# A change to a kernel

A Trainium2 kernel in raw Bass. Each change is traced through the code before it is run; then its result is given, and at the end why.

## The inputs

The reference program's inputs, by name, type and shape:

~~~text
x: float32 [1250, 512]
src: int32 [41250]
dst: int32 [41250]
edge_attr_8: float32 [41250, 8]
L0_gnn_ln_g: float32 [512]
L0_gnn_ln_b: float32 [512]
L0_gnn_Wq: float32 [512, 512]
L0_gnn_bq: float32 [512]
L0_gnn_Wk: float32 [512, 512]
L0_gnn_bk: float32 [512]
L0_gnn_Wv: float32 [512, 512]
L0_gnn_bv: float32 [512]
L0_gnn_W1: float32 [512, 512]
L0_gnn_b1: float32 [512]
L0_gnn_W2: float32 [512, 512]
L0_gnn_b2: float32 [512]
L0_mix_Wq: float32 [512, 512]
L0_mix_bq: float32 [512]
L0_mix_Wk: float32 [512, 512]
L0_mix_bk: float32 [512]
L0_mix_Wv: float32 [512, 512]
L0_mix_bv: float32 [512]
L0_mix_Wp: float32 [512, 512]
L0_mix_bp: float32 [512]
~~~

## The kernel

This version passes the check below. Parts that the changes do not touch are left out, as marked.

~~~python
import concourse.bass as bass
from concourse import mybir
from contextlib import ExitStack
F32 = mybir.dt.float32
BF16 = mybir.dt.bfloat16
I32 = mybir.dt.int32
U32 = mybir.dt.uint32
ALU = mybir.AluOpType
ACT = mybir.ActivationFunctionType
AX = mybir.AxisListType
N, D, H = 1250, 512, 8
HD = D // H
E = 41250
P = 125
NT = N // P
T = E // P
KC = D // 128
LO = 114
HI = -(-N // LO)
CAT = LO + HI
ROW = 2 + H
G = 3
SG = 15
NG = T // G
NS = T // SG
HV = HD + 1
BIG = 3.0e38
RNE = 12582912.0
RNE256 = RNE * 256
SCALE = HD ** -0.5
EPS = 1e-5
ZC = 1000
ZR = 10
ZD = N * N * H // (P * ZC * ZR)
class Count:
    def __init__(self, eng, sem):
        self.eng, self.sem, self.n, self.adds = eng, sem, 0, 0
    def inc(self, instruction):
        instruction.then_inc(self.sem, 1)
        self.n = self.n + 1
        self.adds += 1
    def link(self, instruction):
        self.inc(instruction)
        self.eng.wait_ge(self.sem, self.n)
def steps(eng, total, unroll, head=None, tail=0, chains=()):
    head = unroll if head is None else head
    passes = (total - head - tail) // unroll
    assert passes > 0 and head + passes * unroll + tail == total
    def run(step):
        for s in range(head):
            if s == head - unroll:
                at = [(c.n, c.adds) for c in chains]
            step(s, s % unroll)
        per = [c.adds - a[1] for c, a in zip(chains, at)]
        start = [(c.n, c.adds) for c in chains]
        with eng.Fori(0, passes) as i:
            for c, a, p in zip(chains, start, per):
                c.n = i * p + a[0]
            for j in range(unroll):
                step(i * unroll + (head + j), (head + j) % unroll)
            assert [c.adds - a[1] for c, a in zip(chains, start)] == per
        for c, a, p in zip(chains, start, per):
            c.n = a[0] + passes * p
        for s in range(total - tail, total):
            step(s, s % unroll)
    return run
def past(s, n):
    return s >= n if isinstance(s, int) else True
def gps_layer(nc, x, src, dst, w_edge, ln_g, ln_b, Wq, bq, Wk, bk, Wv, bv, W1, b1, W2, b2,
              mWq, mbq, mWk, mbk, mWv, mbv, mWp, mbp, out, dbg=None):
    ctx = ExitStack()
    with ctx:
        ctx.enter_context(nc.allow_non_contiguous_dma(reason="columns of biases; rows of edges"))
        def sb(name, shape, dt=F32):
            return ctx.enter_context(nc.sbuf_tensor(name, shape, dt))
        def sem(name):
            return ctx.enter_context(nc.semaphore(name))
        def dram(name, shape):
            return nc.dram_tensor(name, shape, F32).ap()
# ... lines 80 to 82 left out
        XN = sb("XN", [P, NT, D])
        V1 = sb("V1", [P, NT, H, HV])
        W = [sb(f"W{i}", [128, KC, D]) for i in range(3)]
        KQ = sb("KQ", [128, 10000])
        XR = sb("XR", [128, 15600])
        ident = sb("ident", [128, 128])
# ... lines 89 to 95 left out
        cols = sb("cols", [128, 6, KC])
        qbias = sb("qbias", [128, KC])
        minus1 = sb("minus1", [128, 1])
        eps_c = sb("eps_c", [128, 1])
# ... lines 100 to 107 left out
        sel = sb("sel", [P, G, HI])
# ... lines 109 to 111 left out
        mv = sb("mv", [P, 2])
        rstd = sb("rstd", [P, 2])
        ta = [sb(f"ta{i}", [P, D]) for i in range(2)]
        tb = [sb(f"tb{i}", [128, KC, 128]) for i in range(2)]
# ... lines 116 to 120 left out
        KT = KQ[:, 0:5000].rearrange("p (k n) -> p k n", k=KC)
        QT = KQ[:, 5000:10000].rearrange("p (k n) -> p k n", k=KC)
        QM = KT
        hist = XR[0:CAT, 0:HI * T].rearrange("p (h t) -> p h t", h=HI)
        hist_flat = XR[0:LO, 0:HI * T]
        cum = XR[0:LO, 3640:3640 + HI * T + 1]
        baseA = XR[0:CAT, 8192:8192 + HI * T // 2].bitcast(BF16).rearrange("p (h t) -> p h t", h=HI)
        baseB = XR[0:CAT, 10010:10010 + HI * T // 2].bitcast(BF16).rearrange("p (h t) -> p h t", h=HI)
        qz = [XR[:, 8200 + 1000 * i:9200 + 1000 * i].rearrange("p (k b n) -> p k b n", k=KC, b=2) for i in range(2)]
        stage = [XR[0:P, 4096 * i:4096 * i + 4096] for i in range(2)]
        rows = XR[0:P, 0:T * ROW].rearrange("p (t c) -> p t c", c=ROW)
        Z0 = T * ROW
# ... lines 133 to 143 left out
        PT = [KQ[0:P, 0:10000].rearrange("p (t o h) -> p t o h", t=NT, h=H),
              XR[0:P, 0:10000].rearrange("p (t o h) -> p t o h", t=NT, h=H)]
        def kq(i, shape):
            a = KQ[0:shape[0], 5000 + 520 * i:5000 + 520 * i + 512]
            return a
# ... lines 149 to 156 left out
        bank = [ctx.enter_context(nc.psum_tensor(f"bank{i}", [128, 512], F32)) for i in range(8)]
        s_ldE, s_ldW, s_ldx, s_ldb, s_ldwm, s_ldwp, s_ldw12, s_ldbm = (sem(n) for n in (
            "edges_loaded", "weights_loaded", "x_loaded", "biases_loaded", "mix_weights_loaded",
            "proj_loaded", "w12_loaded", "mix_biases_loaded"))
        s_ldb2 = sem("b2_loaded")
        s_const = sem("consts_ready")
        s_zero = sem("zeroed")
        s_d = sem("dve_chain")
# ... lines 165 to 175 left out
        s_catT = sem("catT_ready")
        s_eq = sem("equal_ready")
        s_rank = sem("rank_ready")
        s_bse = sem("base_gathered")
        s_pos = sem("pos_ready")
        s_xh = sem("normed")
        s_xhT = sem("normed_transposed")
        s_x2 = sem("x2T_ready")
        s_qk = sem("qkv_ready")
        s_qe = sem("q_evacuated")
        s_ve = sem("kv_evacuated")
        s_qs = sem("q_staged")
        s_sc = sem("score_bank_ready")
        s_sa = sem("score_even_evacuated")
        s_sd = sem("score_odd_evacuated")
# ... lines 191 to 233 left out
        s_sq = sem("sqrt_ready")
        s_var = sem("var_ready")
        s_out = sem("out_stored")
        block = ctx.enter_context(nc.Block())
        wv = lambda a: a.rearrange("(k p) n -> p k n", p=128)
# ... lines 239 to 251 left out
            def feed_a(g, half):
                if past(g, 2):
                    sp.wait_ge(s_Adone[half], (g + (-half)) * (8 * SG))
                sp.dma_start(payr[half][:, :, 2:ROW], w_tiles[:, bass.ds(g * SG, SG), :]).then_inc(s_feed[half], 16)
                sp.wait_ge(s_pos, (g + 1) * (SG // G))
                sp.dma_start(payr[half][:, :, 0:2], od[:, bass.ds(g * SG, SG), :]).then_inc(s_feed[half], 16)
                sp.dma_start(idxr[half][:, :], pos[:, bass.ds(g * SG, SG)]).then_inc(s_feed[half], 16)
# ... lines 259 to 268 left out
            def drain(half, g):
                sp.dma_start(score[:, bass.ds(g * SG, SG), :],
                             payr[half][:, :, :].rearrange("p t c -> p (t c)")[:, 0:SG * H].rearrange("p (t h) -> p t h", h=H)).then_inc(s_drain[half], 16)
            def feed_b(g, half):
                if past(g, 2):
                    sp.wait_ge(s_Bdone[half], (g + (-half)) * (8 * SG))
                    drain(half, g + (-2))
                sp.dma_start(idxr[half][:, :], idxB[:, bass.ds(g * SG, SG)]).then_inc(s_feedB[half], 16)
# ... lines 277 to 283 left out
            def feed_c(g, half):
                if past(g, 2):
                    sp.wait_ge(s_Cdone[half], (g + (-half)) * (8 * SG))
                sp.dma_start(payr[half][:, :, :].rearrange("p t c -> p (t c)")[:, 0:SG * H].rearrange("p (t h) -> p t h", h=H),
                             probs[:, bass.ds(g * SG, SG), :]).then_inc(s_feedC[half], 16)
                sp.dma_start(idxr[half][:, :], idxC[:, bass.ds(g * SG, SG)]).then_inc(s_feedC[half], 16)
# ... lines 290 to 293 left out
            def tail(c, half):
                if past(c, 2):
                    sp.wait_ge(s_pv, c + (-1))
                sp.dma_start(PT[half].rearrange("p t o h -> p t (o h)"), pt[:, :, bass.ds(c * (P * H), P * H)]).then_inc(s_ptl[half], 16)
                if past(c, 1):
                    sp.wait_ge(s_fin, c)
                sp.dma_start(tc[:, :], x[bass.ds(c * P, P), :]).then_inc(s_xrl, 16)
# ... lines 301 to 304 left out
        def _(pool):
            pool.memset(ident[:, :], 0.0).then_inc(s_const, 1)
            pool.memset(negtri[:, :], -2.0).then_inc(s_const, 1)
            pool.memset(tri[:, :], 1.0).then_inc(s_const, 1)
            pool.memset(zero[:, :], 0.0).then_inc(s_const, 1)
            pool.memset(ones[:, :], 1.0).then_inc(s_const, 1)
            pool.memset(minus1[:, :], -1.0).then_inc(s_const, 1)
            pool.memset(eps_c[:, :], EPS).then_inc(s_const, 1)
            pool.memset(V1[:, :, :, HD:HV], 1.0).then_inc(s_const, 1)
            pool.memset(halo[:, :, :], -1.0).then_inc(s_const, 1)
            pool.iota(iota_i[:, :], [[1, CAT]], base=0, channel_multiplier=0).then_inc(s_const, 1)
            pool.wait_ge(s_const, 10)
            pool.affine_select(out=ident[:, :], in_=ident[:, :], compare_op=ALU.not_equal, fill=1.0,
                               base=0, pattern=[[-1, 128]], channel_multiplier=1).then_inc(s_const, 1)
            pool.affine_select(out=negtri[:, :], in_=negtri[:, :], compare_op=ALU.is_ge, fill=0.0,
                               base=0, pattern=[[1, 128]], channel_multiplier=-1).then_inc(s_const, 1)
            pool.affine_select(out=tri[:, :], in_=tri[:, :], compare_op=ALU.is_gt, fill=0.0,
                               base=0, pattern=[[1, LO]], channel_multiplier=-1).then_inc(s_const, 1)
            pc = Count(pool, s_p)
            def wait_apart(semaphore, value):
                if value is not None:
                    pool.wait_ge(semaphore, value)
                if not (isinstance(pc.n, int) and pc.n == 0):
                    pool.wait_ge(s_p, pc.n)
                pc.inc(pool.tensor_tensor(out=idle[0:1, 0:1], in0=minus1[0:1, :], in1=minus1[0:1, :], op=ALU.add))
            def stream(feed, per, done, emit):
                def body(g, half):
                    wait_apart(feed[half], (g + (-half)) * (per // 2) + per)
                    emit(g, half, done[half])
                steps(pool, NS, 2, chains=(pc,))(body)
            def scatter_rows(g, half, done):
                for k in range(SG):
                    pool.indirect_dma_start(out=sorted_rows, out_offset=bass.IndirectOffsetOnAxis(ap=idxr[half][:, k:k + 1], axis=0),
                                            in_=payr[half][:, k, :], in_offset=None).then_inc(done, 16)
            stream(s_feed, 48, s_Adone, scatter_rows)
            for half in range(2):
                pool.wait_ge(s_st[half], 16 * 15)
            def gather_scores(g, half, done):
                wait_apart(s_drain[half], (g + (-half)) * 8 if past(g, 2) else None)
                ring = payr[half][:, :, :].rearrange("p t c -> p (t c)")
                for k in range(SG):
                    pool.indirect_dma_start(out=ring[:, k * H:(k + 1) * H], out_offset=None, in_=score_tab,
                                            in_offset=bass.IndirectOffsetOnAxis(ap=idxr[half][:, k:k + 1], axis=0)).then_inc(done, 16)
            stream(s_feedB, 16, s_Bdone, gather_scores)
            pool.wait_ge(s_zero, 16 * ZD)
            def insert_probs(g, half, done):
                ring = payr[half][:, :, :].rearrange("p t c -> p (t c)")
                for k in range(SG):
                    pool.indirect_dma_start(out=prob_tab, out_offset=bass.IndirectOffsetOnAxis(ap=idxr[half][:, k:k + 1], axis=0),
                                            in_=ring[:, k * H:(k + 1) * H], in_offset=None,
                                            bounds_check=N * N - 1, oob_is_err=False).then_inc(done, 16)
            stream(s_feedC, 32, s_Cdone, insert_probs)
        @block.scalar
        def _(act):
            ch = Count(act, s_a)
            act.wait_ge(s_const, 10)
            zt = prob_tab.rearrange("(p z) h -> p (z h)", p=P)
            for i in range(ZD):
                act.dma_start(zt[:, i * ZR * ZC:(i + 1) * ZR * ZC].rearrange("p (r z) -> p r z", z=ZC),
                              zero[:, :].unsqueeze(1).to_broadcast([P, ZR, ZC])).then_inc(s_zero, 16)
            def hist_evac(g, u):
                act.wait_ge(s_catH, g + 1)
                act.activation(hist[0:LO, :, bass.ds(g * G, G)].rearrange("p h t -> p t h"),
                               bank[u][0:LO, 0:G * HI].rearrange("p (t h) -> p t h", t=G), ACT.Copy).then_inc(s_hist, 1)
            act.wait_ge(s_d, 1)
            steps(act, NG, 4, head=6)(hist_evac)
            act.wait_ge(s_const, 10)
            def ranks(g, half):
                act.wait_ge(s_eq, g + 1)
                if past(g, 2):
                    act.wait_ge(s_pos, g + (-1))
                for k in range(G):
                    act.activation(relu_out[:, half * G + k, 0:P], bank[2 + half][0:P, k * 128:k * 128 + P], ACT.Relu,
                                   bias=minus1[0:P, :], accum_out=rank[half][:, k:k + 1]).then_inc(s_rank, 1)
            steps(act, NG, 2)(ranks)
            act.wait_ge(s_ldb, 16 * 7)
            ch.link(act.mul(qbias[:, :], cols[:, 2, :], SCALE))
            def qkv(t, half):
                for r in range(2):
                    act.wait_ge(s_var, t * 2 + (r + 1))
                    act.activation(rstd[:, r:r + 1], mv[:, 1:2], ACT.Sqrt, bias=eps_c[0:P, :]).then_inc(s_sq, 1)
                act.wait_ge(s_xhT, t + 1)
                if past(t, 2):
                    act.wait_ge(s_qk, t * 3 + (-3))
                for k in range(KC):
                    act.activation(tb[half][:, k, 0:P], bank[0][:, k * 128:k * 128 + P], ACT.Identity,
                                   bias=cols[:, 1, k:k + 1], scale=cols[:, 0, k:k + 1]).then_inc(s_x2, 1)
                act.wait_ge(s_qk, t * 3 + 1)
                for m in range(KC):
                    act.activation(QT[:, m, bass.ds(t * P, P)], bank[1][:, m * 128:m * 128 + P], ACT.Identity,
                                   bias=qbias[:, m:m + 1], scale=SCALE).then_inc(s_qe, 1)
            steps(act, NT, 2, chains=(ch,))(qkv)
            st = score_tab.rearrange("(o d) h -> o (d h)", d=N)
            DC = [(0, 512), (512, 512), (1024, N - 1024)]
            def scores(t, half):
                for c, (d0, dn) in enumerate(DC):
                    s = t * 3 + c
                    ring = (half * 3 + c) % 2
                    stg = stage[ring][:, 0:dn * H].rearrange("p (d h) -> p d h", h=H)
                    if past(t, 1) or c == 2:
                        act.wait_ge(s_st[ring], (t + (-half)) * 24 + 16 * ((half * 3 + c) // 2))
                    for h in range(0, H, 2):
                        act.wait_ge(s_sc, s * H + (h + 1))
                        act.activation(stg[:, :, h], bank[h][0:P, 0:dn], ACT.Copy).then_inc(s_sa, 1)
                    act.wait_ge(s_sa, s * 4 + 4)
                    act.wait_ge(s_sd, s * 4 + 4)
                    act.dma_start(st[bass.ds(t * P, P), d0 * H:(d0 + dn) * H], stage[ring][:, 0:dn * H]).then_inc(s_st[ring], 16)
            steps(act, NT, 2)(scores)
            for i, a in enumerate((mWq, mWk, mWv)):
                act.dma_start(W[i][:, :, :], wv(a)).then_inc(s_ldwm, 16)
            for i, a in enumerate((mbk, mbv, mbp)):
                act.dma_start(bias_row[i][:, :], a.partition_broadcast(P)).then_inc(s_ldbm, 16)
            def mix1(t, half):
                act.wait_ge(s_xsT, t + 1)
                if past(t, 2):
                    act.wait_ge(s_mp, t * 3 + (-3))
                act.activation(tb[half][:, :, 0:P], bank[0][:, :].rearrange("p (k n) -> p k n", k=KC)[:, :, 0:P], ACT.Copy).then_inc(s_xnT, 1)
                act.wait_ge(s_mmin, t * 2 + 1)
                act.activation(qe[:, :, 0:P], qe[:, :, 0:P], ACT.Exp).then_inc(s_mexp, 1)
                act.wait_ge(s_mmin, t * 2 + 2)
                act.activation(me, me, ACT.Exp).then_inc(s_mexp, 1)
            steps(act, NT, 2)(mix1)
            act.wait_ge(s_mp, 3 * NT)
            for i, a in enumerate((W1, W2)):
                act.dma_start(W[i][:, :, :], wv(a)).then_inc(s_ldw12, 16)
            act.dma_start(W[2][:, :, :], wv(mWp)).then_inc(s_ldwp, 16)
            def mix2(t, half):
                act.wait_ge(s_moT, t + 1)
                if past(t, 1):
                    act.wait_ge(s_my, t)
                act.activation(tb[0][:, :, 0:P], bank[4][:, :].rearrange("p (k n) -> p k n", k=KC)[:, :, 0:P], ACT.Copy).then_inc(s_moe, 1)
            steps(act, NT, 2)(mix2)
            act.wait_ge(s_mye, NT)
            act.dma_start(bias_row[0][:, :], b2.partition_broadcast(P)).then_inc(s_ldb2, 16)
            act.wait_ge(s_zm, 1)
            act.activation(zc[2], zc[2], ACT.Exp).then_inc(s_ex, 1)
            def tail(c, half):
                act.wait_ge(s_vT, c + 1)
                act.activation(tb[0][:, :, 0:P], bank[2][:, :].rearrange("p (k n) -> p k n", k=KC)[:, :, 0:P], ACT.Copy).then_inc(s_vTe, 1)
                act.wait_ge(s_y1, c + 1)
                for m in range(KC):
                    act.activation(tb[1][:, m, 0:P], bank[3][:, m * 128:m * 128 + P], ACT.Identity,
                                   bias=cols[:, 5, m:m + 1]).then_inc(s_y1e, 1)
                act.wait_ge(s_var, 2 * NT + 1 + c)
                act.activation(rstd[:, 0:1], mv[:, 1:2], ACT.Sqrt, bias=eps_c[0:P, :]).then_inc(s_sq, 1)
                act.wait_ge(s_fin, c + 1)
                act.dma_start(out[bass.ds(c * P, P), :], ta[1][:, :]).then_inc(s_out, 16)
            steps(act, NT, 2)(tail)
        @block.tensor
        def _(pe):
# ... lines 455 to 462 left out
            def histogram(g, u):
                pe.wait_ge(s_cat, g + 1)
                if past(g, 4):
                    pe.wait_ge(s_hist, g + (-3))
                for k in range(G):
                    last = mm(bank[u][0:LO, k * HI:(k + 1) * HI], cat[u][:, k, 0:LO], cat[u][:, k, LO:CAT], start=True, stop=True)
                last.then_inc(s_catH, 1)
            steps(pe, NG, 4, head=6)(histogram)
            pe.wait_ge(s_tot, 1)
            mm(bank[6][0:LO, 0:HI], tri[:, :], small[:, 0, :], start=True, stop=False)
            mm(bank[6][0:LO, 0:HI], ones[:, :], small[:, 1, :], start=False, stop=True).then_inc(s_start, 1)
            pe.wait_ge(s_base, 1)
            def transpose_cat(g, u):
                tr = bank[u % 2][0:CAT, 0:G * 64].bitcast(BF16).rearrange("p (k n) -> p k n", k=G)
                pe.wait_ge(s_cat, NG + g + 1)
                if past(g, 2):
                    pe.wait_ge(s_catT, g + (-1))
                for k in range(G):
                    last = nc.tensor.transpose(tr[:, k, 0:P], cat[u][:, k, 0:CAT], identb[0:P, 0:P])
                last.then_inc(s_trp, 1)
            def ranking(g, u):
                half = u % 2
                if past(NG - 1, g + 1) if isinstance(g, int) else True:
                    transpose_cat(g + 1, (u + 1) % 4)
                pe.wait_ge(s_catT, g + 1)
                if past(g, 2):
                    pe.wait_ge(s_rank, g * 3 + (-3))
                    pe.wait_ge(s_pos, g + (-1))
                for k in range(G):
                    eq = bank[2 + half][0:P, k * 128:k * 128 + P]
                    mm(eq, catT[half][:, k, 0:P], catT[half][:, k, 0:P], start=True, stop=False)
                    last = mm(eq, identb[0:P, 0:P], negtri[:, 0:P], start=False, stop=True)
                last.then_inc(s_eq, 1)
                for k in range(G):
                    b = bank[4 + half][0:P, k * HI:(k + 1) * HI]
                    mm(b, catT[half][:, k, 0:P], baseA[:, :, bass.ds(g * G + k, 1)], start=True, stop=False)
                    last = mm(b, catT[half][:, k, 0:P], baseB[:, :, bass.ds(g * G + k, 1)], start=False, stop=True)
                last.then_inc(s_bse, 1)
            transpose_cat(0, 0)
            steps(pe, NG, 4, head=5, tail=1)(ranking)
            pe.wait_ge(s_ldW, 48)
            def qkv(t, half):
                pe.wait_ge(s_xh, t + 1)
                if past(t, 1):
                    pe.wait_ge(s_x2, t * 4)
                for k in range(KC):
                    last = nc.tensor.transpose(bank[0][:, k * 128:k * 128 + P], ta[half][:, k * 128:(k + 1) * 128], ident[0:P, 0:P])
                last.then_inc(s_xhT, 1)
                pe.wait_ge(s_x2, t * 4 + 4)
                for j in range(2):
                    if past(t, 1):
                        pe.wait_ge((s_qe, s_ve)[j], t * (4, 5)[j])
                    for m in range(KC):
                        for k in range(KC):
                            last = mm(bank[1 + j][:, m * 128:m * 128 + P], W[j][:, k, m * 128:(m + 1) * 128], tb[half][:, k, 0:P],
                                      start=(k == 0), stop=(k == KC - 1))
                    last.then_inc(s_qk, 1)
                for k in range(KC):
                    last = mm(bank[3][0:P, :], tb[half][:, k, 0:P], W[2][:, k, :], start=(k == 0), stop=(k == KC - 1))
                last.then_inc(s_qk, 1)
            steps(pe, NT, 2)(qkv)
            DC = [(0, 512), (512, 512), (1024, N - 1024)]
            pe.wait_ge(s_qe, 4 * NT)
            pe.wait_ge(s_ve, 5 * NT)
            def scores(t, half):
                pe.wait_ge(s_qs, t + 1)
                for c, (d0, dn) in enumerate(DC):
                    s = t * 3 + c
                    for h in range(H):
                        if past(t, 1) or c > 0:
                            pe.wait_ge((s_sa, s_sd)[h % 2], s * 4 + (h // 2 - 3))
                        mm(bank[h][0:P, 0:dn], qz[half][:, h // 2, h % 2, :], KT[:, h // 2, d0:d0 + dn],
                           start=True, stop=True).then_inc(s_sc, 1)
            steps(pe, NT, 2)(scores)
            pe.wait_ge(s_ldwm, 48)
            pe.wait_ge(s_sa, 4 * 3 * NT)
            pe.wait_ge(s_sd, 4 * 3 * NT)
            def mix1(t, half):
                pe.wait_ge(s_xs, t + 1)
                if past(t, 1):
                    pe.wait_ge(s_xnT, t)
                for k in range(KC):
                    last = nc.tensor.transpose(bank[0][:, k * 128:k * 128 + P], ta[half][:, k * 128:(k + 1) * 128], ident[0:P, 0:P])
                last.then_inc(s_xsT, 1)
                pe.wait_ge(s_xnT, t + 1)
                if past(t, 1):
                    pe.wait_ge(s_mk, t)
                for m in range(KC):
                    for k in range(KC):
                        last = mm(bank[1][:, m * 128:m * 128 + P], W[0][:, k, m * 128:(m + 1) * 128], tb[half][:, k, 0:P],
                                  start=(k == 0), stop=(k == KC - 1))
                last.then_inc(s_mp, 1)
                for j in range(1, 3):
                    for k in range(KC):
                        last = mm(bank[1 + j][0:P, :], tb[half][:, k, 0:P], W[j][:, k, :], start=(k == 0), stop=(k == KC - 1))
                    last.then_inc(s_mp, 1)
                pe.wait_ge(s_mk, t + 1)
                if past(t, 1):
                    pe.wait_ge(s_kva, t)
                for k in range(KC):
                    last = mm(bank[4 + k // 2][:, (k % 2) * 2 * HV:(k % 2 + 1) * 2 * HV], km[:, k * 128:(k + 1) * 128],
                              vm[:, 2 * k:2 * k + 2, :], start=True, stop=True)
                last.then_inc(s_kv, 1)
# ... lines 566 to 627 left out
        def _(dve):
            ch = Count(dve, s_d)
            v = nc.vector
            ch.link(v.memset(XR[0:CAT, 8192:11830], 0.0))
            dve.wait_ge(s_ldE, 32)
            ch.link(v.tensor_copy(KQ[0:110, 0:750], XR[0:110, 4000:4750].bitcast(I32)))
            dve.wait_ge(s_const, 13)
            ch.link(v.tensor_copy(identb[:, :], ident[:, :]))
            v.tensor_copy(iota[:, :], iota_i[:, :]).then_inc(s_cast, 1)
# ... lines 637 to 645 left out
            ch.link(v.scalar_tensor_tensor(out=lo[:, :], in0=hi[:, :], scalar=-float(LO), in1=key, op0=ALU.mult, op1=ALU.add))
            def build_cat(g, half):
                lo_b = lo[:, bass.ds(g * G, G)].unsqueeze(2)
                hi_b = hi[:, bass.ds(g * G, G)].unsqueeze(2)
                v.tensor_tensor(cat[half][:, :, 0:LO], lo_b.to_broadcast([P, G, LO]),
                                iota[:, 0:LO].unsqueeze(1).to_broadcast([P, G, LO]), ALU.is_equal)
                v.tensor_tensor(cat[half][:, :, LO:CAT], hi_b.to_broadcast([P, G, HI]),
                                iota[:, 0:HI].unsqueeze(1).to_broadcast([P, G, HI]), ALU.is_equal).then_inc(s_cat, 1)
            def hist_cats(g, u):
                if past(g, 4):
                    dve.wait_ge(s_catH, g + (-3))
                build_cat(g, u)
            steps(dve, NG, 4, head=6)(hist_cats)
            dve.wait_ge(s_hist, NG)
            ch.link(v.memset(cum[:, 0:1], 0.0))
            ch.link(v.tensor_tensor_scan(cum[:, 1:1 + HI * T], hist_flat, zero[0:LO, 0:1].to_broadcast([LO, HI * T]), 0.0, ALU.add, ALU.add))
# ... lines 662 to 670 left out
            v.tensor_tensor(baseB[0:LO, :, :], hist[0:LO, :, :], baseA[0:LO, :, :], ALU.subtract).then_inc(s_base, 1)
            def evacuate_catT(g, u):
                dve.wait_ge(s_trp, g + 1)
                if past(g, 2):
                    dve.wait_ge(s_bse, g + (-1))
                tr = bank[u % 2][0:CAT, 0:G * 64].bitcast(BF16).rearrange("p (k n) -> p k n", k=G)
                v.tensor_copy(catT[u % 2][:, :, 0:P], tr[:, :, 0:P]).then_inc(s_catT, 1)
            def position(g, u):
                dve.wait_ge(s_bse, g + 1)
                ch.link(v.tensor_tensor(sel[:, :, :], bank[4 + u % 2][0:P, 0:G * HI].rearrange("p (k h) -> p k h", k=G),
                                        cat[u][:, :, LO:CAT], ALU.mult))
                ch.link(v.tensor_reduce(sel1[:, :], sel[:, :, :], AX.X, ALU.add))
                dve.wait_ge(s_rank, g * 3 + 3)
                v.tensor_tensor(pos[:, bass.ds(g * G, G)], sel1[:, :], rank[u % 2][:, :], ALU.add).then_inc(s_pos, 1)
            def positions(g, u):
                known = isinstance(g, int)
                if not known or g + 2 < NG:
                    build_cat(g + 2, (u + 2) % 4)
                if not known or g + 1 < NG:
                    evacuate_catT(g + 1, (u + 1) % 4)
                if past(g, 1):
                    position(g + (-1), (u - 1) % 4)
                    dve.wait_ge(s_pos, g)
            build_cat(0, 0)
            build_cat(1, 1)
            evacuate_catT(0, 0)
            steps(dve, NG, 4, head=8, tail=2, chains=(ch,))(positions)
            position(NG - 1, (NG - 1) % 4)
            def wait_apart(semaphore, value):
                dve.wait_ge(semaphore, value)
                ch.inc(v.memset(idle[0:1, 1:2], 0.0))
            def normalize(dst_ap, src_ap, var_n):
                wait_apart(s_d, ch.n)
                ch.inc(v.bn_stats(stat[:, :], src_ap))
                wait_apart(s_d, ch.n)
                v.bn_aggr(mv[:, :], stat[:, :]).then_inc(s_var, 1)
                return var_n
            def finish_norm(dst_ap, src_ap, r, sq_n):
                dve.wait_ge(s_sq, sq_n)
                ch.link(v.reciprocal(rstd[:, r:r + 1], rstd[:, r:r + 1]))
                return v.tensor_scalar(dst_ap, src_ap, mv[:, 0:1], rstd[:, r:r + 1], ALU.subtract, ALU.mult)
            dve.wait_ge(s_ldx, 16)
            dve.wait_ge(s_ldb, 16 * 7)
            def qkv(t, half):
                xt = XN[:, bass.ds(t, 1), :].rearrange("p a d -> p (a d)")
                normalize(None, xt, None)
                ch.link(finish_norm(xt, xt, 0, t * 2 + 1))
                normalize(None, xt, None)
                if past(t, 2):
                    dve.wait_ge(s_xhT, t + (-1))
                finish_norm(ta[half][:, :], xt, 1, t * 2 + 2).then_inc(s_xh, 1)
                dve.wait_ge(s_qk, t * 3 + 2)
                for m in range(KC):
                    v.tensor_scalar(KT[:, m, bass.ds(t * P, P)], bank[2][:, m * 128:m * 128 + P], cols[:, 3, m:m + 1], None, ALU.add).then_inc(s_ve, 1)
                dve.wait_ge(s_qk, t * 3 + 3)
                v.tensor_tensor(V1[:, bass.ds(t, 1), :, 0:HD].rearrange("p a h c -> p (a h) c"), bank[3][0:P, :].rearrange("p (h c) -> p h c", h=H),
                                bias_row[0][:, :].rearrange("p (h c) -> p h c", h=H), ALU.add).then_inc(s_ve, 1)
            steps(dve, NT, 2, chains=(ch,))(qkv)
            dve.wait_ge(s_bse, NG)
            ch.link(v.memset(XR[:, 8200:10200], 0.0))
            dve.wait_ge(s_qe, 4 * NT)
            dve.wait_ge(s_qk, 3 * NT)
            DC = [(0, 512), (512, 512), (1024, N - 1024)]
            def scores(t, half):
                if past(t, 2):
                    dve.wait_ge(s_sc, t * 24 + (-24))
                v.tensor_copy(qz[half][0:64, :, 0, :], QT[0:64, :, bass.ds(t * P, P)])
                v.tensor_copy(qz[half][64:128, :, 1, :], QT[64:128, :, bass.ds(t * P, P)]).then_inc(s_qs, 1)
                for c, (d0, dn) in enumerate(DC):
                    s = t * 3 + c
                    ring = (half * 3 + c) % 2
                    stg = stage[ring][:, 0:dn * H].rearrange("p (d h) -> p d h", h=H)
                    if past(t, 1) or c == 2:
                        dve.wait_ge(s_st[ring], (t + (-half)) * 24 + 16 * ((half * 3 + c) // 2))
                    for h in range(1, H, 2):
                        dve.wait_ge(s_sc, s * H + (h + 1))
                        v.tensor_copy(stg[:, :, h], bank[h][0:P, 0:dn]).then_inc(s_sd, 1)
            steps(dve, NT, 2)(scores)
            idxB = flag[4].bitcast(U32)
            dve.wait_ge(s_rows, 48)
            v.scalar_tensor_tensor(out=idxB, in0=rows[:, :, 0], scalar=float(N), in1=rows[:, :, 1], op0=ALU.mult, op1=ALU.add).then_inc(s_idxB, 1)
# ... lines 752 to 754 left out
            def mix1(t, half):
                if past(t, 2):
                    dve.wait_ge(s_xsT, t + (-1))
                v.tensor_copy(ta[half][:, :], XN[:, bass.ds(t, 1), :].rearrange("p a d -> p (a d)")).then_inc(s_xs, 1)
                dve.wait_ge(s_mp, t * 3 + 1)
                if past(t, 1):
                    dve.wait_ge(s_kv, t)
                for m in range(KC):
                    last = v.tensor_scalar(qe[:, m, 0:P], bank[1][:, m * 128:m * 128 + P], cols[:, 4, m:m + 1], 0.0, ALU.add, ALU.min)
                last.then_inc(s_mmin, 1)
                for m in range(KC):
                    last = v.tensor_scalar(qt[:, m, 0:P], bank[1][:, m * 128:m * 128 + P], cols[:, 4, m:m + 1], 0.0, ALU.add, ALU.max)
                ch.link(last)
                dve.wait_ge(s_mexp, t * 2 + 1)
                ch.link(v.tensor_tensor(QM[:, :, bass.ds(t * P, P)], qt[:, :, 0:P], qe[:, :, 0:P], ALU.add))
                dve.wait_ge(s_mp, t * 3 + 2)
                ch.link(v.tensor_tensor(mt, bank[2][0:P, :], bias_row[0][:, :], ALU.add))
                v.tensor_scalar(me, mt, 0.0, None, ALU.min).then_inc(s_mmin, 1)
                dve.wait_ge(s_mp, t * 3 + 3)
                ch.link(v.tensor_tensor(vm[:, :, 0:HD], bank[3][0:P, :].rearrange("p (h c) -> p h c", h=H),
                                        bias_row[1][:, :].rearrange("p (h c) -> p h c", h=H), ALU.add))
                dve.wait_ge(s_mexp, t * 2 + 2)
                v.scalar_tensor_tensor(out=km, in0=mt, scalar=0.0, in1=me, op0=ALU.max, op1=ALU.add).then_inc(s_mk, 1)
                dve.wait_ge(s_kv, t + 1)
                for b in range(2):
                    got = bank[4 + b][:, 0:4 * HV].rearrange("p (k b c) -> p k b c", k=2, b=2)
                    for a in range(2):
                        block_ = kv[64 * a:64 * a + 64, 2 * b:2 * b + 2, a, :]
                        last = v.tensor_tensor(block_, got[64 * a:64 * a + 64, :, a, :], block_, ALU.add)
                last.then_inc(s_kva, 1)
                dve.wait_ge(s_kva, t + 1)
# ... lines 786 to 836 left out
            def max_scan(initial):
                for h in range(H):
                    last = v.tensor_tensor_scan(fh[:, h, :], cut, zh[:, h, :], initial(h), ALU.add, ALU.max)
                ch.link(last)
# ... lines 841 to 847 left out
            def back_scan(initial):
                for h in range(H):
                    last = v.tensor_tensor_scan(mh[:, h, ::-1], same_next[:, ::-1], fh[:, h, ::-1], initial(h), ALU.mult, ALU.add)
                ch.link(last)
# ... lines 852 to 859 left out
            def sum_scan(initial):
                for h in range(H):
                    last = v.tensor_tensor_scan(sh[:, h, :], pair_prev, ph[:, h, :], initial(h), ALU.mult, ALU.add)
                ch.link(last)
# ... lines 864 to 935 left out
_INS = ['x', 'src', 'dst', 'edge_attr_8', 'L0_gnn_ln_g', 'L0_gnn_ln_b', 'L0_gnn_Wq', 'L0_gnn_bq', 'L0_gnn_Wk', 'L0_gnn_bk',
        'L0_gnn_Wv', 'L0_gnn_bv', 'L0_gnn_W1', 'L0_gnn_b1', 'L0_gnn_W2', 'L0_gnn_b2', 'L0_mix_Wq', 'L0_mix_bq',
        'L0_mix_Wk', 'L0_mix_bk', 'L0_mix_Wv', 'L0_mix_bv', 'L0_mix_Wp', 'L0_mix_bp']
_OUTS = [((N, D), 'float32')]
def kernel(**inputs):
# ... lines 941 to 946 left out
    for name in _INS:
        a = _np.ascontiguousarray(inputs[name])
        arrays[f"in_{name}_dram"] = a
        args.append(nc.dram_tensor(f"in_{name}_dram", a.shape, _mybir.dt.from_np(a.dtype), kind="ExternalInput").ap())
    for i, (shape, dtype) in enumerate(_OUTS):
        dt = _mybir.dt.from_np(_np.dtype(dtype))
        args.append(nc.dram_tensor(f"out_{i}_dram", shape, dt, kind="ExternalOutput").ap())
# ... lines 954 to 958 left out
~~~

## The check

Each version is built for the chip and then run in the instruction-level simulator with its race detector on. The run must end, and the outputs must be finite and agree with the reference within bounds. A version can fail by a data race, a semaphore race, a deadlock, NaN or inf, wrong values, a read of memory that it has not written, or a refusal by the build. The simulator fills memory that was never written with NaN and refuses most reads of bytes that still belong to an earlier tile.

## Change 1, to the kernel above

~~~diff
--- before.py
+++ after.py
@@ -23,6 +23,9 @@
 SG = 15
 NG = T // G
 NS = T // SG
+R0, R1, R2 = 10, 4, 6
+assert R0 + NT * (R1 + R2) == NG
+DC = [(0, 512), (512, 512), (1024, N - 1024)]
 HV = HD + 1
 BIG = 3.0e38
 RNE = 12582912.0
@@ -126,7 +129,7 @@
         cum = XR[0:LO, 3640:3640 + HI * T + 1]
         baseA = XR[0:CAT, 8192:8192 + HI * T // 2].bitcast(BF16).rearrange("p (h t) -> p h t", h=HI)
         baseB = XR[0:CAT, 10010:10010 + HI * T // 2].bitcast(BF16).rearrange("p (h t) -> p h t", h=HI)
-        qz = [XR[:, 8200 + 1000 * i:9200 + 1000 * i].rearrange("p (k b n) -> p k b n", k=KC, b=2) for i in range(2)]
+        qz = [XR[:, 11832 + 1000 * i:12832 + 1000 * i].rearrange("p (k b n) -> p k b n", k=KC, b=2) for i in range(2)]
         stage = [XR[0:P, 4096 * i:4096 * i + 4096] for i in range(2)]
         rows = XR[0:P, 0:T * ROW].rearrange("p (t c) -> p t c", c=ROW)
         Z0 = T * ROW
@@ -357,16 +360,14 @@
         @block.scalar
         def _(act):
             ch = Count(act, s_a)
-            act.wait_ge(s_const, 10)
             zt = prob_tab.rearrange("(p z) h -> p (z h)", p=P)
-            for i in range(ZD):
-                act.dma_start(zt[:, i * ZR * ZC:(i + 1) * ZR * ZC].rearrange("p (r z) -> p r z", z=ZC),
+            def clear_table(i):
+                act.dma_start(zt[:, bass.ds(i * (ZR * ZC), ZR * ZC)].rearrange("p (r z) -> p r z", z=ZC),
                               zero[:, :].unsqueeze(1).to_broadcast([P, ZR, ZC])).then_inc(s_zero, 16)
             def hist_evac(g, u):
                 act.wait_ge(s_catH, g + 1)
                 act.activation(hist[0:LO, :, bass.ds(g * G, G)].rearrange("p h t -> p t h"),
                                bank[u][0:LO, 0:G * HI].rearrange("p (t h) -> p t h", t=G), ACT.Copy).then_inc(s_hist, 1)
-            act.wait_ge(s_d, 1)
             steps(act, NG, 4, head=6)(hist_evac)
             act.wait_ge(s_const, 10)
             def ranks(g, half):
@@ -376,26 +377,40 @@
                 for k in range(G):
                     act.activation(relu_out[:, half * G + k, 0:P], bank[2 + half][0:P, k * 128:k * 128 + P], ACT.Relu,
                                    bias=minus1[0:P, :], accum_out=rank[half][:, k:k + 1]).then_inc(s_rank, 1)
-            steps(act, NG, 2)(ranks)
+            for g in range(R0):
+                ranks(g, g % 2)
             act.wait_ge(s_ldb, 16 * 7)
             ch.link(act.mul(qbias[:, :], cols[:, 2, :], SCALE))
+            def root(t, r):
+                act.wait_ge(s_var, t * 2 + (r + 1))
+                act.activation(rstd[:, r:r + 1], mv[:, 1:2], ACT.Sqrt, bias=eps_c[0:P, :]).then_inc(s_sq, 1)
             def qkv(t, half):
-                for r in range(2):
-                    act.wait_ge(s_var, t * 2 + (r + 1))
-                    act.activation(rstd[:, r:r + 1], mv[:, 1:2], ACT.Sqrt, bias=eps_c[0:P, :]).then_inc(s_sq, 1)
+                more = not (isinstance(t, int) and t == NT - 1)
+                g = lambda i: (t * R1 + (R0 + i), (R0 + i) % 2)
                 act.wait_ge(s_xhT, t + 1)
                 if past(t, 2):
                     act.wait_ge(s_qk, t * 3 + (-3))
                 for k in range(KC):
-                    act.activation(tb[half][:, k, 0:P], bank[0][:, k * 128:k * 128 + P], ACT.Identity,
+                    act.activation(tb[half][:, k, 0:P], bank[4][:, k * 128:k * 128 + P], ACT.Identity,
                                    bias=cols[:, 1, k:k + 1], scale=cols[:, 0, k:k + 1]).then_inc(s_x2, 1)
+                if more:
+                    root(t + 1, 0)
+                ranks(*g(0))
+                if more:
+                    root(t + 1, 1)
                 act.wait_ge(s_qk, t * 3 + 1)
                 for m in range(KC):
-                    act.activation(QT[:, m, bass.ds(t * P, P)], bank[1][:, m * 128:m * 128 + P], ACT.Identity,
+                    act.activation(QT[:, m, bass.ds(t * P, P)], bank[5][:, m * 128:m * 128 + P], ACT.Identity,
                                    bias=qbias[:, m:m + 1], scale=SCALE).then_inc(s_qe, 1)
-            steps(act, NT, 2, chains=(ch,))(qkv)
+                for i in range(1, R1):
+                    ranks(*g(i))
+            root(0, 0)
+            root(0, 1)
+            steps(act, NT, 2, tail=2, chains=(ch,))(qkv)
+            act.wait_ge(s_qk, 3 * NT)
+            for i, a in enumerate((mWq, mWk, mWv)):
+                act.dma_start(W[i][:, :, :], wv(a)).then_inc(s_ldwm, 16)
             st = score_tab.rearrange("(o d) h -> o (d h)", d=N)
-            DC = [(0, 512), (512, 512), (1024, N - 1024)]
             def scores(t, half):
                 for c, (d0, dn) in enumerate(DC):
                     s = t * 3 + c
@@ -405,13 +420,14 @@
                         act.wait_ge(s_st[ring], (t + (-half)) * 24 + 16 * ((half * 3 + c) // 2))
                     for h in range(0, H, 2):
                         act.wait_ge(s_sc, s * H + (h + 1))
-                        act.activation(stg[:, :, h], bank[h][0:P, 0:dn], ACT.Copy).then_inc(s_sa, 1)
+                        act.activation(stg[:, :, h], bank[4 + h % 4][0:P, 0:dn], ACT.Copy).then_inc(s_sa, 1)
+                        if h % 4 == 2:
+                            i = 2 * c + h // 4
+                            ranks(t * R2 + (R0 + NT * R1 + i), i % 2)
                     act.wait_ge(s_sa, s * 4 + 4)
                     act.wait_ge(s_sd, s * 4 + 4)
                     act.dma_start(st[bass.ds(t * P, P), d0 * H:(d0 + dn) * H], stage[ring][:, 0:dn * H]).then_inc(s_st[ring], 16)
-            steps(act, NT, 2)(scores)
-            for i, a in enumerate((mWq, mWk, mWv)):
-                act.dma_start(W[i][:, :, :], wv(a)).then_inc(s_ldwm, 16)
+            steps(act, NT, 2, tail=2)(scores)
             for i, a in enumerate((mbk, mbv, mbp)):
                 act.dma_start(bias_row[i][:, :], a.partition_broadcast(P)).then_inc(s_ldbm, 16)
             def mix1(t, half):
@@ -423,6 +439,7 @@
                 act.activation(qe[:, :, 0:P], qe[:, :, 0:P], ACT.Exp).then_inc(s_mexp, 1)
                 act.wait_ge(s_mmin, t * 2 + 2)
                 act.activation(me, me, ACT.Exp).then_inc(s_mexp, 1)
+                clear_table(t)
             steps(act, NT, 2)(mix1)
             act.wait_ge(s_mp, 3 * NT)
             for i, a in enumerate((W1, W2)):
@@ -494,34 +511,39 @@
                     last = mm(eq, identb[0:P, 0:P], negtri[:, 0:P], start=False, stop=True)
                 last.then_inc(s_eq, 1)
                 for k in range(G):
-                    b = bank[4 + half][0:P, k * HI:(k + 1) * HI]
+                    b = bank[2 + half][0:P, 384 + k * HI:384 + (k + 1) * HI]
                     mm(b, catT[half][:, k, 0:P], baseA[:, :, bass.ds(g * G + k, 1)], start=True, stop=False)
                     last = mm(b, catT[half][:, k, 0:P], baseB[:, :, bass.ds(g * G + k, 1)], start=False, stop=True)
                 last.then_inc(s_bse, 1)
             transpose_cat(0, 0)
-            steps(pe, NG, 4, head=5, tail=1)(ranking)
+            for g in range(R0):
+                ranking(g, g % 4)
             pe.wait_ge(s_ldW, 48)
             def qkv(t, half):
+                def rank_next(i):
+                    ranking(t * R1 + (R0 + i), (R0 + i) % 4)
                 pe.wait_ge(s_xh, t + 1)
                 if past(t, 1):
                     pe.wait_ge(s_x2, t * 4)
                 for k in range(KC):
-                    last = nc.tensor.transpose(bank[0][:, k * 128:k * 128 + P], ta[half][:, k * 128:(k + 1) * 128], ident[0:P, 0:P])
+                    last = nc.tensor.transpose(bank[4][:, k * 128:k * 128 + P], ta[half][:, k * 128:(k + 1) * 128], ident[0:P, 0:P])
                 last.then_inc(s_xhT, 1)
+                rank_next(0)
                 pe.wait_ge(s_x2, t * 4 + 4)
                 for j in range(2):
                     if past(t, 1):
                         pe.wait_ge((s_qe, s_ve)[j], t * (4, 5)[j])
                     for m in range(KC):
                         for k in range(KC):
-                            last = mm(bank[1 + j][:, m * 128:m * 128 + P], W[j][:, k, m * 128:(m + 1) * 128], tb[half][:, k, 0:P],
+                            last = mm(bank[5 + j][:, m * 128:m * 128 + P], W[j][:, k, m * 128:(m + 1) * 128], tb[half][:, k, 0:P],
                                       start=(k == 0), stop=(k == KC - 1))
                     last.then_inc(s_qk, 1)
+                    rank_next(1 + j)
                 for k in range(KC):
-                    last = mm(bank[3][0:P, :], tb[half][:, k, 0:P], W[2][:, k, :], start=(k == 0), stop=(k == KC - 1))
+                    last = mm(bank[7][0:P, :], tb[half][:, k, 0:P], W[2][:, k, :], start=(k == 0), stop=(k == KC - 1))
                 last.then_inc(s_qk, 1)
-            steps(pe, NT, 2)(qkv)
-            DC = [(0, 512), (512, 512), (1024, N - 1024)]
+                rank_next(3)
+            steps(pe, NT, 2, tail=2)(qkv)
             pe.wait_ge(s_qe, 4 * NT)
             pe.wait_ge(s_ve, 5 * NT)
             def scores(t, half):
@@ -529,11 +551,14 @@
                 for c, (d0, dn) in enumerate(DC):
                     s = t * 3 + c
                     for h in range(H):
-                        if past(t, 1) or c > 0:
-                            pe.wait_ge((s_sa, s_sd)[h % 2], s * 4 + (h // 2 - 3))
-                        mm(bank[h][0:P, 0:dn], qz[half][:, h // 2, h % 2, :], KT[:, h // 2, d0:d0 + dn],
+                        if past(t, 1) or c > 0 or h >= 4:
+                            pe.wait_ge((s_sa, s_sd)[h % 2], s * 4 + (h // 2 - 1))
+                        mm(bank[4 + h % 4][0:P, 0:dn], qz[half][:, h // 2, h % 2, :], KT[:, h // 2, d0:d0 + dn],
                            start=True, stop=True).then_inc(s_sc, 1)
-            steps(pe, NT, 2)(scores)
+                        if h % 4 == 3:
+                            i = 2 * c + h // 4
+                            ranking(t * R2 + (R0 + NT * R1 + i), (R0 + NT * R1 + R2 * half + i) % 4)
+            steps(pe, NT, 2, tail=2)(scores)
             pe.wait_ge(s_ldwm, 48)
             pe.wait_ge(s_sa, 4 * 3 * NT)
             pe.wait_ge(s_sd, 4 * 3 * NT)
@@ -628,6 +653,7 @@
         def _(dve):
             ch = Count(dve, s_d)
             v = nc.vector
+            ch.link(v.memset(XR[:, 11832:13832], 0.0))
             ch.link(v.memset(XR[0:CAT, 8192:11830], 0.0))
             dve.wait_ge(s_ldE, 32)
             ch.link(v.tensor_copy(KQ[0:110, 0:750], XR[0:110, 4000:4750].bitcast(I32)))
@@ -677,7 +703,7 @@
                 v.tensor_copy(catT[u % 2][:, :, 0:P], tr[:, :, 0:P]).then_inc(s_catT, 1)
             def position(g, u):
                 dve.wait_ge(s_bse, g + 1)
-                ch.link(v.tensor_tensor(sel[:, :, :], bank[4 + u % 2][0:P, 0:G * HI].rearrange("p (k h) -> p k h", k=G),
+                ch.link(v.tensor_tensor(sel[:, :, :], bank[2 + u % 2][0:P, 384:384 + G * HI].rearrange("p (k h) -> p k h", k=G),
                                         cat[u][:, :, LO:CAT], ALU.mult))
                 ch.link(v.tensor_reduce(sel1[:, :], sel[:, :, :], AX.X, ALU.add))
                 dve.wait_ge(s_rank, g * 3 + 3)
@@ -694,8 +720,8 @@
             build_cat(0, 0)
             build_cat(1, 1)
             evacuate_catT(0, 0)
-            steps(dve, NG, 4, head=8, tail=2, chains=(ch,))(positions)
-            position(NG - 1, (NG - 1) % 4)
+            for g in range(R0):
+                positions(g, g % 4)
             def wait_apart(semaphore, value):
                 dve.wait_ge(semaphore, value)
                 ch.inc(v.memset(idle[0:1, 1:2], 0.0))
@@ -711,31 +737,46 @@
                 return v.tensor_scalar(dst_ap, src_ap, mv[:, 0:1], rstd[:, r:r + 1], ALU.subtract, ALU.mult)
             dve.wait_ge(s_ldx, 16)
             dve.wait_ge(s_ldb, 16 * 7)
-            def qkv(t, half):
-                xt = XN[:, bass.ds(t, 1), :].rearrange("p a d -> p (a d)")
-                normalize(None, xt, None)
-                ch.link(finish_norm(xt, xt, 0, t * 2 + 1))
-                normalize(None, xt, None)
+            tile = lambda t: XN[:, bass.ds(t, 1), :].rearrange("p a d -> p (a d)")
+            def norm_first(t):
+                normalize(None, tile(t), None)
+            def norm_again(t):
+                ch.link(finish_norm(tile(t), tile(t), 0, t * 2 + 1))
+                normalize(None, tile(t), None)
+            def norm_done(t, half):
                 if past(t, 2):
                     dve.wait_ge(s_xhT, t + (-1))
-                finish_norm(ta[half][:, :], xt, 1, t * 2 + 2).then_inc(s_xh, 1)
+                finish_norm(ta[half][:, :], tile(t), 1, t * 2 + 2).then_inc(s_xh, 1)
+            def qkv(t, half):
+                more = not (isinstance(t, int) and t == NT - 1)
+                g = lambda i: (t * R1 + (R0 + i), (R0 + i) % 4)
+                if more:
+                    norm_first(t + 1)
+                positions(*g(0))
+                if more:
+                    norm_again(t + 1)
+                positions(*g(1))
+                if more:
+                    norm_done(t + 1, 1 - half)
+                positions(*g(2))
                 dve.wait_ge(s_qk, t * 3 + 2)
                 for m in range(KC):
-                    v.tensor_scalar(KT[:, m, bass.ds(t * P, P)], bank[2][:, m * 128:m * 128 + P], cols[:, 3, m:m + 1], None, ALU.add).then_inc(s_ve, 1)
+                    v.tensor_scalar(KT[:, m, bass.ds(t * P, P)], bank[6][:, m * 128:m * 128 + P], cols[:, 3, m:m + 1], None, ALU.add).then_inc(s_ve, 1)
+                positions(*g(3))
                 dve.wait_ge(s_qk, t * 3 + 3)
-                v.tensor_tensor(V1[:, bass.ds(t, 1), :, 0:HD].rearrange("p a h c -> p (a h) c"), bank[3][0:P, :].rearrange("p (h c) -> p h c", h=H),
+                v.tensor_tensor(V1[:, bass.ds(t, 1), :, 0:HD].rearrange("p a h c -> p (a h) c"), bank[7][0:P, :].rearrange("p (h c) -> p h c", h=H),
                                 bias_row[0][:, :].rearrange("p (h c) -> p h c", h=H), ALU.add).then_inc(s_ve, 1)
-            steps(dve, NT, 2, chains=(ch,))(qkv)
-            dve.wait_ge(s_bse, NG)
-            ch.link(v.memset(XR[:, 8200:10200], 0.0))
+            norm_first(0)
+            norm_again(0)
+            norm_done(0, 0)
+            steps(dve, NT, 2, tail=2, chains=(ch,))(qkv)
             dve.wait_ge(s_qe, 4 * NT)
-            dve.wait_ge(s_qk, 3 * NT)
-            DC = [(0, 512), (512, 512), (1024, N - 1024)]
-            def scores(t, half):
+            def stage_q(t, half):
                 if past(t, 2):
                     dve.wait_ge(s_sc, t * 24 + (-24))
                 v.tensor_copy(qz[half][0:64, :, 0, :], QT[0:64, :, bass.ds(t * P, P)])
                 v.tensor_copy(qz[half][64:128, :, 1, :], QT[64:128, :, bass.ds(t * P, P)]).then_inc(s_qs, 1)
+            def scores(t, half):
                 for c, (d0, dn) in enumerate(DC):
                     s = t * 3 + c
                     ring = (half * 3 + c) % 2
@@ -744,8 +785,15 @@
                         dve.wait_ge(s_st[ring], (t + (-half)) * 24 + 16 * ((half * 3 + c) // 2))
                     for h in range(1, H, 2):
                         dve.wait_ge(s_sc, s * H + (h + 1))
-                        v.tensor_copy(stg[:, :, h], bank[h][0:P, 0:dn]).then_inc(s_sd, 1)
-            steps(dve, NT, 2)(scores)
+                        v.tensor_copy(stg[:, :, h], bank[4 + h % 4][0:P, 0:dn]).then_inc(s_sd, 1)
+                        if h % 4 == 3:
+                            i = 2 * c + h // 4
+                            positions(t * R2 + (R0 + NT * R1 + i), (R0 + NT * R1 + R2 * half + i) % 4)
+                    if c == 1 and not (isinstance(t, int) and t == NT - 1):
+                        stage_q(t + 1, 1 - half)
+            stage_q(0, 0)
+            steps(dve, NT, 2, tail=2, chains=(ch,))(scores)
+            position(NG - 1, (NG - 1) % 4)
             idxB = flag[4].bitcast(U32)
             dve.wait_ge(s_rows, 48)
             v.scalar_tensor_tensor(out=idxB, in0=rows[:, :, 0], scalar=float(N), in1=rows[:, :, 1], op0=ALU.mult, op1=ALU.add).then_inc(s_idxB, 1)
~~~

### Trace

1. Hunks in order.
- Constants: `R0, R1, R2 = 10, 4, 6`, an assert, global `DC`.
- `qz` moves to `XR` columns 11832..13832.
- ACT: the first `s_const` wait and the `s_d` wait go; table zeroing becomes `clear_table`.
- ACT: `ranks` 0..9 unrolled, four more per `qkv` tile; `root` split out; evacuations read banks 4, 5; mix weight loads move up behind `s_qk`.
- ACT `scores`: `bank[4 + h % 4]`, six `ranks` per tile.
- ACT `mix1`: `clear_table(t)`.
- PE `ranking`: `b` moves from `bank[4 + half]` to `bank[2 + half]`, column 384 on; `qkv` uses banks 4..7 with `rank_next`.
- PE `scores`: four banks, new `s_sa`/`s_sd` counts, `ranking` interleaved.
- DVE: memset of the new `qz`; `position` reads `bank[2 + u % 2]`; `positions` 0..9 unrolled; norms pipelined one tile ahead; banks 6, 7; `stage_q`; `position(NG - 1)` after `scores`.

2. Build checks. T = 330, NG = 110, 10 + 10·10 = 110, so the assert holds. `steps(..., NT, 2, tail=2)`: head 2, passes 3, 2 + 6 + 2 = 10. On DVE, tiles 0, 1 and every loop pair add the same number to `ch`: `more` is true and `past(g, 1)` is true for g ≥ 10; the shorter tile 9 lies in the tail, after the assert. `b` ends at 384 + 33 = 417 ≤ 512; `eq` ends at 256 + 125 = 381, so the bytes are disjoint. ZD = 12,500,000 / 1,250,000 = 10 = NT, so `clear_table` 0..9 brings `s_zero` to 160 = `16 * ZD`. Its offset comes from a loop register on the DRAM side only, and its source `zero` is covered by the remaining `act.wait_ge(s_const, 10)`.

3. Slot indices. In `qkv`, g = 4t + 10 + i, so g mod 4 = (10 + i) mod 4. In `scores`, g = 6t + 50 + i and 6t mod 4 = 6·half mod 4; for ACT g mod 2 = i mod 2. Tile 9 gives g = 104..109; `ranking(109)` skips the transpose, `positions(108)` skips `build_cat`, `positions(109)` skips both. The three engines agree.

4. Does the removed `act.wait_ge(s_d, 1)` open anything? `hist` covers columns 0..3630, outside both memsets. `hist_evac` waits `s_catH`, which follows `s_cat`, which DVE raises after both linked memsets. The order survives through that chain.

5. New `qz`: `baseB` ends at 10010 + 1815 = 11825, `qz[1]` ends at 13832 ≤ 15600, `stage` ends at 8192. The memset of 11832:13832 is linked before any use, so the unwritten halves read zero. Other views of `XR` (lines 133 to 143) are left out and are not judged.

6. Banks 2 and 3 now hold both `eq` and `b`. Is each access to the bank ordered? g = 0, PE: six `eq` matmuls into `bank[2]`, the last with `last.then_inc(s_eq, 1)`. PE then issues, with no wait, six matmuls into `b = bank[2 + half][0:P, 384 + k * HI:...]`. ACT `ranks(0, 0)`: `act.wait_ge(s_eq, g + 1)` passes at `s_eq` = 1, and three Relu activations read `bank[2 + half][0:P, k * 128:k * 128 + P]`. ACT has no wait on `s_bse`. PE's only wait on `s_rank` is `g * 3 + (-3)`, placed before `eq`, which concerns group g − 2 and is absent at g = 0. Both accesses span partitions 0..124, all four quadrants. The same increment of `s_eq` that releases ACT leaves PE writing that bank. The Trainium skill, "PSUM — Partial Sum Buffer", states that two engines on one bank and quadrant collide even at disjoint columns, and that guards must go by bank and not by address. This is an unordered PE write against an ACT read of `bank[2 + half]`, bank 2 at g = 0, present for every g.

7. A second pair in the same bank. `position(0, 0)` waits `s_bse` ≥ 1 and reads `bank[2][0:P, 384:417]`; its `dve.wait_ge(s_rank, g * 3 + 3)` comes only after that read. ACT's three reads of bank 2 for g = 0 are unordered with it. The same page counts read against read as a collision. Before the change `b` had banks 4 and 5 to itself, so neither pair existed.

8. Written-bits in the shared bank. Each `eq` group completes (start, stop) before the next start; each `b` group likewise. A start clears bits and not data, and no group is open across another's start, so the sums are right. Reuse at g of the bank that g − 2 used is held by `s_rank` ≥ 3g − 3 and `s_pos` ≥ g − 1.

9. Can the interleaved `qkv` deadlock? Tile 0: after `positions(9)`, `s_catT` = 11, `s_pos` = 9, cat 11 built. `ranking(10)` needs `s_catT` 11, `s_rank` 27, `s_pos` 9: all met. ACT: `root(1, 0)` needs `s_var` 3 from `norm_first(1)`, which has no foreign wait; `ranks(10)` follows. `positions(10)` needs `s_trp` 12, `s_bse` 10, `s_rank` 30: met. `norm_again(1)` needs `s_sq` 3 and gives `s_var` 4 for `root(1, 1)`. `ranking(11)` needs `s_catT` 12, `s_pos` 10 from `positions(10)`. `positions(11)` needs `s_rank` 33 from `ranks(10)`. `positions(12)` needs `s_rank` 36 from `ranks(11)`, which follows the Q evacuation at `s_qk` 1, raised before `ranking(11)`. `ranking(13)` needs `s_pos` 12 from `positions(12)`. Later tiles shift every count by a fixed amount, and tile 9 only drops work. No cycle forms.

10. Banks 4..7 in `qkv`: bank 4 is reused behind `s_x2` ≥ 4t, bank 5 behind `s_qe` ≥ 4t, banks 6 and 7 behind `s_ve` ≥ 5t. `ta[1 - half]` for tile t + 1 waits `s_xhT` ≥ t, the transpose of tile t − 1. `rstd` and `mv` alternate through `s_var` and `s_sq`. The moved weight loads sit behind `act.wait_ge(s_qk, 3 * NT)`, the last read of `W`.

11. `scores`: head h reuses the bank of head h − 4, whose evacuation is number 4s + (h − 4)//2 + 1 = 4s + h//2 − 1. For s = 0, h = 4 the wait is `s_sa` ≥ 1; for s = 1, h = 1 it is `s_sd` ≥ 3, head 5 of s = 0, bank 5; for s = 29, h = 7 it is 118. All match. `ranking(50)` follows h = 3 and feeds `ranks(50)`, issued after ACT's h = 2 copy; h = 4 needs only ACT's h = 0 copy, so progress holds. `stage_q(t + 1)` waits `s_sc` ≥ 24t, the end of tile t − 1, the last reader of that `qz` half.

12. Entry to `mix1`: PE waits `s_xs` ≥ 1, raised on DVE after `position(109)`, whose bank read is linked and which waits `s_rank` ≥ 330. Banks 0..3 are free by then. The SP load of `rows` over `stage[0]` is left out and is not judged.

13. Weighing. The counts, indices and waits of the interleaving close. The fault of step 6 is structural: no semaphore separates PE's `b` writes from ACT's `eq` reads in bank 2, and it is met at g = 0, before any other new code of the ranking phase. The ACT/DVE pair of step 7 comes second. The remaining doubt is whether the race detector tracks PSUM by bank or by byte, since the columns are disjoint. The forecast is a PSUM bank conflict reported as a data race.

Verdict before the run: it fails with a data race (chance of passing: 17 in 100).

### Result

The version failed with a data race.

~~~text
PsumBankConflict: PSUM bank conflict (core 0): Activation READ(bank2) and the earlier PE WRITE(bank2) both use PSUM bank 2, partitions 0-31, and nothing orders them: the earlier instruction is PE instruction #356 and engine Activation is only synchronized with PE instructions through #350.
Prior Instruction I-2297 :  PE Matmult out=[dt.float32@bank2_set+406:[[512, 125], [1, 11]]] in=[dt.bfloat16@XR_set+20022:[[31200, 125], [330, 11]], dt.bfloat16@catT0_set+256:[[384, 125], [1, 125]]] start_tensor_calc=False stop_tensor_calc=True tile_size=(128, 128) tile_position=(0, 0)  update:S[base_gathered]++1
Current Instruction I-1053 : ACT Activation wait:S[equal_ready]>=1 out=[dt.bfloat16@relu_out_set:[[768, 125], [1, 125]], dt.float32@rank0_set:[[3, 125], [1, 1]]] in=[dt.float32@bank2_set:[[512, 125], [1, 125]], dt.float32@minus1_set:[[1, 125], [1, 1]], 1, 0] func=ActivationFunctionType.Relu  update:S[rank_ready]++1
~~~

## Trying a fix

Steps 6 and 7 found it. ACT, released by `equal_ready` >= 1 and synchronized through PE #350, reads bank2 while PE #356 writes column 406. In this patch ACT waits for `s_bse`, and DVE's `b` read waits for `s_rank`; `b` cannot go back to banks 4 and 5, because banks 4 to 7 are taken.

~~~diff
--- before.py
+++ after.py
@@ -373,4 +373,5 @@
             def ranks(g, half):
                 act.wait_ge(s_eq, g + 1)
+                act.wait_ge(s_bse, g + 1)
                 if past(g, 2):
                     act.wait_ge(s_pos, g + (-1))
@@ -704,8 +705,8 @@
             def position(g, u):
                 dve.wait_ge(s_bse, g + 1)
+                dve.wait_ge(s_rank, g * 3 + 3)
                 ch.link(v.tensor_tensor(sel[:, :, :], bank[2 + u % 2][0:P, 384:384 + G * HI].rearrange("p (k h) -> p k h", k=G),
                                         cat[u][:, :, LO:CAT], ALU.mult))
                 ch.link(v.tensor_reduce(sel1[:, :], sel[:, :, :], AX.X, ALU.add))
-                dve.wait_ge(s_rank, g * 3 + 3)
                 v.tensor_tensor(pos[:, bass.ds(g * G, G)], sel1[:, :], rank[u % 2][:, :], ALU.add).then_inc(s_pos, 1)
             def positions(g, u):
~~~

Each shared bank now passes from PE to ACT to DVE, and `ranking(g + 2)` already waits for both readers. PE raises `s_bse` right after `s_eq` with no wait between, and `position` already needed `s_rank`, so no cycle should form and no count changes. The remaining risk is a second fault in left-out lines: views of `XR` or `KQ`, or SP loads that overlap the longer ranking phase. A pass is likely. Chance of passing: 77 in 100.

The patched version passed the check.

The pass confirms that ordering the accesses to banks 2 and 3 suffices in the check; it was not run on a chip. The patch cures the fault. It gives up the overlap of the Relus with the `b` matmuls and with DVE's `sel` product. The kept `s_eq` wait is redundant beside `s_bse`. Issuing `b` before `eq` would let `s_eq` alone guard ACT. Neither hunk was tested alone.

## Why change 1 failed

The rule is that of the Trainium skill, "PSUM — Partial Sum Buffer": two engines are kept apart by bank and partition quadrant, whatever the columns. Such an overlap raises `PSUM_COLLISION` and corrupts reads, so a chip can be harmed too where the two accesses overlap in time (not run). In the passing kernel `act.wait_ge(s_eq, g + 1)` was enough, because `b` lay in `bank[4 + half]`, which `ranks` never reads.

The trace in hindsight. Step 6 decided it, and it holds. The doubt in step 13, "by bank or by byte", is settled for two engines: the message reports a conflict between disjoint columns, so between two engines the detector goes by bank and partitions, not by byte. The ACT/DVE pair of step 7 is not named in the message. The patched version orders it too, but no run tested that pair alone. The interleaving of steps 9 to 12 ran to the end in the patched version. Steps 5 and 12 left the other `XR` views and the load of `rows` unjudged, and no fault showed there in the passing run.

To carry over. When a change packs a second matmul output into spare columns of a PSUM bank, list every engine that touches that bank in the same partition quadrants. Check that each reader is ordered, one way or the other, against every PE write there, not only against those to its own columns. Readers on two different engines must also be ordered against each other there.
